# Per-quad scratch memset on GpSimd in the gather loops of layers 2 and 3, with its own buffer and semaphore

A Trainium2 kernel in raw Bass, reviewed for correctness before it was run.

## The reference

~~~python
import numpy as np
import jax
import jax.numpy as jnp
def _softmax(x, axis=-1):
    return jax.nn.softmax(x, axis=axis)
def _gelu(x):
    return jax.nn.gelu(x, approximate=True)
def _silu(x):
    return jax.nn.silu(x)
def _sigmoid(x):
    return jax.nn.sigmoid(x)
def _layernorm(x, axis=-1, eps=1e-05):
    m = jnp.mean(x, axis=axis, keepdims=True)
    v = jnp.var(x, axis=axis, keepdims=True)
    return (x - m) / jnp.sqrt(v + eps)
def _scatter_add(tgt, idx, src, axis=0):
    return tgt.at[idx].add(src)
def _segment_sum(src, seg, n):
    return jax.ops.segment_sum(src, seg, n)
kernel_name = 'mk_gnn_preln_d4_gnn_r32_447097'
def setup_inputs(seed: int=0):
    np.random.seed(seed)
    _w = jnp.asarray
    def _rec_inputs():
        import jax
        import jax.numpy as jnp
        _gk = jax.random.key(seed)
        x = -0.000202 + 1 * jax.random.normal(jax.random.fold_in(_gk, 1), (3125, 128), jnp.float32)
        src = jax.random.randint(jax.random.fold_in(_gk, 2), (100000,), 0, 3125, jnp.int32)
        dst = jnp.minimum((3125 * jax.random.uniform(jax.random.fold_in(_gk, 3), (100000,)) ** 2.0).astype(jnp.int32), 99999)
        _o = jnp.argsort(dst, stable=True)
        src = src[_o]
        dst = dst[_o]
        edge_attr_32 = 0.000196303 + 1.00016 * jax.random.normal(jax.random.fold_in(_gk, 12), (100000, 32), jnp.float32)
        edge_type_8 = jax.random.randint(jax.random.fold_in(_gk, 14), (100000,), 0, 8, jnp.int32)
        edge_weight = jax.random.uniform(jax.random.fold_in(_gk, 15), (100000,), jnp.float32, 0.0, 0.999999)
        return (x, src, dst, edge_attr_32, edge_type_8, edge_weight)
    x, src, dst, edge_attr_32, edge_type_8, edge_weight = _rec_inputs()
    def _L0_gnn_setup():
        import jax, jax.numpy as jnp
        import numpy as np
        N, F, H, E = (50000, 128, 128, 25000)
        BN_EPS = 1e-05
        key = jax.random.key(seed)
        k1, k2, k3, k4, k5, k6 = jax.random.split(key, 6)
        return {'feature': jax.random.normal(k1, (N, F), dtype=jnp.float32), 'weight': jax.random.normal(k2, (F, H), dtype=jnp.float32) * (1.0 / np.sqrt(H)), 'bias': jax.random.normal(k3, (H,), dtype=jnp.float32) * (1.0 / np.sqrt(H)), 'bn_gamma': jnp.ones((H,), dtype=jnp.float32), 'bn_beta': jnp.zeros((H,), dtype=jnp.float32), 'edge_weight': jax.random.uniform(k4, (E,), dtype=jnp.float32), 'edge_row': jax.random.randint(k5, (E,), 0, N, dtype=jnp.int32), 'edge_col': jax.random.randint(k6, (E,), 0, N, dtype=jnp.int32)}
    _L0_gnn_all = _L0_gnn_setup()
    _L0_gnn_in = {k: v for k, v in _L0_gnn_all.items() if k in ('weight', 'bias', 'bn_gamma', 'bn_beta')}
    del _L0_gnn_all
    def _L1_gnn_setup():
        import jax, jax.numpy as jnp
        import numpy as np
        N_NODES = 50000
        N_EDGES = 25000
        IN_FEAT = 128
        OUT_FEAT = 128
        NUM_REL = 8
        key = jax.random.key(seed)
        k_h, k_w, k_s, k_d, k_r = jax.random.split(key, 5)
        h = jax.random.normal(k_h, (N_NODES, IN_FEAT), dtype=jnp.float32)
        gain = float(np.sqrt(2.0))
        bound = gain * float(np.sqrt(6.0 / (IN_FEAT + OUT_FEAT)))
        weight = jax.random.uniform(k_w, (NUM_REL, IN_FEAT, OUT_FEAT), dtype=jnp.float32, minval=-bound, maxval=bound)
        src = jax.random.randint(k_s, (N_EDGES,), 0, N_NODES, dtype=jnp.int64)
        dst = jax.random.randint(k_d, (N_EDGES,), 0, N_NODES, dtype=jnp.int64)
        rel = jax.random.randint(k_r, (N_EDGES,), 0, NUM_REL, dtype=jnp.int64)
        return {'h': h, 'weight': weight, 'src': src, 'dst': dst, 'rel': rel}
    _L1_gnn_all = _L1_gnn_setup()
    _L1_gnn_in = {k: v for k, v in _L1_gnn_all.items() if k in ('weight',)}
    del _L1_gnn_all
    def _L2_gnn_setup():
        import jax, jax.numpy as jnp
        import numpy as np
        N_NODES = 50000
        N_EDGES = 18750
        CHANNELS = 128
        HEADS = 8
        key = jax.random.key(seed)
        k1, k2, k3 = jax.random.split(key, 3)
        x = jax.random.normal(k1, (N_NODES, CHANNELS), dtype=jnp.float32)
        edge_index = jax.random.randint(k2, (2, N_EDGES), 0, N_NODES, dtype=jnp.int32)
        att = jax.random.normal(k3, (HEADS, 2 * (CHANNELS // HEADS)), dtype=jnp.float32)
        return {'x': x, 'edge_index': edge_index, 'att': att}
    _L2_gnn_all = _L2_gnn_setup()
    _L2_gnn_in = {k: v for k, v in _L2_gnn_all.items() if k in ('att',)}
    del _L2_gnn_all
    def _L3_gnn_setup():
        import jax, jax.numpy as jnp
        import numpy as np
        N_NODES = 50000
        N_EDGES = 25000
        IN_F = 128
        OUT_F = 128
        HEADS = 8
        HEAD_DIM = OUT_F // HEADS
        EDGE_F = 32
        key = jax.random.key(seed)
        ks = jax.random.split(key, 14)
        s = lambda fan_in: 1.0 / np.sqrt(fan_in)
        return {'node_features': jax.random.normal(ks[0], (N_NODES, IN_F), jnp.float32), 'edge_index': jax.random.randint(ks[1], (2, N_EDGES), 0, N_NODES, jnp.int64), 'edge_features': jax.random.normal(ks[2], (N_EDGES, EDGE_F), jnp.float32), 'Wq': jax.random.uniform(ks[3], (IN_F, OUT_F), jnp.float32, -s(IN_F), s(IN_F)), 'bq': jnp.zeros((OUT_F,), jnp.float32), 'Wk': jax.random.uniform(ks[4], (IN_F, OUT_F), jnp.float32, -s(IN_F), s(IN_F)), 'bk': jnp.zeros((OUT_F,), jnp.float32), 'Wv': jax.random.uniform(ks[5], (IN_F, OUT_F), jnp.float32, -s(IN_F), s(IN_F)), 'bv': jnp.zeros((OUT_F,), jnp.float32), 'We': jax.random.uniform(ks[6], (EDGE_F, HEADS), jnp.float32, -s(EDGE_F), s(EDGE_F)), 'be': jnp.zeros((HEADS,), jnp.float32), 'Wo': jax.random.uniform(ks[7], (OUT_F, OUT_F), jnp.float32, -s(OUT_F), s(OUT_F)), 'bo': jnp.zeros((OUT_F,), jnp.float32)}
    _L3_gnn_all = _L3_gnn_setup()
    _L3_gnn_in = {k: v for k, v in _L3_gnn_all.items() if k in ('Wq', 'bq', 'Wk', 'bk', 'Wv', 'bv', 'We', 'be', 'Wo', 'bo')}
    del _L3_gnn_all
    return {'x': x, 'src': src, 'dst': dst, 'edge_attr_32': edge_attr_32, 'edge_type_8': edge_type_8, 'edge_weight': edge_weight, 'L0_gnn_weight': _L0_gnn_in['weight'], 'L0_gnn_bias': _L0_gnn_in['bias'], 'L0_gnn_bn_gamma': _L0_gnn_in['bn_gamma'], 'L0_gnn_bn_beta': _L0_gnn_in['bn_beta'], 'L1_gnn_weight': _L1_gnn_in['weight'], 'L2_gnn_att': _L2_gnn_in['att'], 'L3_gnn_Wq': _L3_gnn_in['Wq'], 'L3_gnn_bq': _L3_gnn_in['bq'], 'L3_gnn_Wk': _L3_gnn_in['Wk'], 'L3_gnn_bk': _L3_gnn_in['bk'], 'L3_gnn_Wv': _L3_gnn_in['Wv'], 'L3_gnn_bv': _L3_gnn_in['bv'], 'L3_gnn_We': _L3_gnn_in['We'], 'L3_gnn_be': _L3_gnn_in['be'], 'L3_gnn_Wo': _L3_gnn_in['Wo'], 'L3_gnn_bo': _L3_gnn_in['bo']}
def reference(x, src, dst, edge_attr_32, edge_type_8, edge_weight, L0_gnn_weight, L0_gnn_bias, L0_gnn_bn_gamma, L0_gnn_bn_beta, L1_gnn_weight, L2_gnn_att, L3_gnn_Wq, L3_gnn_bq, L3_gnn_Wk, L3_gnn_bk, L3_gnn_Wv, L3_gnn_bv, L3_gnn_We, L3_gnn_be, L3_gnn_Wo, L3_gnn_bo):
    import jax
    import jax.numpy as jnp
    def _L0_gnn_ref(feature, weight, bias, bn_gamma, bn_beta, edge_weight, edge_row, edge_col):
        import jax, jax.numpy as jnp
        import numpy as np
        N, F, H, E = (50000, 128, 128, 25000)
        BN_EPS = 1e-05
        xw = feature @ weight
        msgs = edge_weight[:, None] * xw[edge_col]
        agg = jax.ops.segment_sum(msgs, edge_row, num_segments=feature.shape[0])
        new_feature = agg + bias
        mean = jnp.mean(new_feature, axis=0)
        var = jnp.var(new_feature, axis=0)
        new_feature = (new_feature - mean) * jax.lax.rsqrt(var + BN_EPS) * bn_gamma + bn_beta
        new_feature = jax.nn.relu(new_feature)
        return feature + new_feature
    def _L1_gnn_ref(h, weight, src, dst, rel):
        import jax, jax.numpy as jnp
        import numpy as np
        N_NODES = 50000
        N_EDGES = 25000
        IN_FEAT = 128
        OUT_FEAT = 128
        NUM_REL = 8
        n_nodes = h.shape[0]
        hw = jnp.einsum('ni,rio->nro', h, weight)
        msg = hw[src, rel]
        out = jax.ops.segment_sum(msg, dst, num_segments=n_nodes)
        return out
    def _L2_gnn_ref(x, edge_index, att):
        import jax, jax.numpy as jnp
        import numpy as np
        N_NODES = 50000
        N_EDGES = 18750
        CHANNELS = 128
        HEADS = 8
        src, dst = (edge_index[0], edge_index[1])
        n = x.shape[0]
        h = att.shape[0]
        d = att.shape[1] // 2
        x_src = x[src].reshape(-1, h, d)
        x_dst = x[dst].reshape(-1, h, d)
        a_src, a_dst = (att[:, :d], att[:, d:])
        alpha = jnp.einsum('ehd,hd->eh', x_src, a_src) + jnp.einsum('ehd,hd->eh', x_dst, a_dst)
        alpha = jnp.where(alpha >= 0, alpha, 0.2 * alpha)
        seg_max = jax.ops.segment_max(alpha, dst, num_segments=n)
        seg_max = jnp.maximum(seg_max, 0.0)
        alpha = jnp.exp(alpha - seg_max[dst])
        seg_sum = jax.ops.segment_sum(alpha, dst, num_segments=n)
        alpha = alpha / jnp.maximum(seg_sum[dst], 1e-10)
        weighted = x_src * alpha[..., None]
        out = jax.ops.segment_sum(weighted, dst, num_segments=n)
        return out.reshape(n, -1)
    def _L3_gnn_ref(node_features, edge_index, edge_features, Wq, bq, Wk, bk, Wv, bv, We, be, Wo, bo):
        import jax, jax.numpy as jnp
        import numpy as np
        N_NODES = 50000
        N_EDGES = 25000
        IN_F = 128
        OUT_F = 128
        HEADS = 8
        HEAD_DIM = OUT_F // HEADS
        EDGE_F = 32
        n_nodes = node_features.shape[0]
        n_edges = edge_index.shape[1]
        sources, targets = (edge_index[0], edge_index[1])
        scale = HEAD_DIM ** (-0.5)
        Q = (node_features @ Wq + bq).reshape(n_nodes, HEADS, HEAD_DIM)
        K = (node_features @ Wk + bk).reshape(n_nodes, HEADS, HEAD_DIM)
        V = (node_features @ Wv + bv).reshape(n_nodes, HEADS, HEAD_DIM)
        Q_t = Q[targets]
        K_s = K[sources]
        V_s = V[sources]
        scores = jnp.sum(Q_t * K_s, axis=-1) * scale
        scores = scores + (edge_features @ We + be)
        max_s = jax.ops.segment_max(scores, targets, num_segments=n_nodes)
        scores = scores - max_s[targets]
        exp_s = jnp.exp(scores)
        denom = jax.ops.segment_sum(exp_s, targets, num_segments=n_nodes) + 1e-10
        probs = exp_s / denom[targets]
        weighted_V = probs[:, :, None] * V_s
        aggregated = jax.ops.segment_sum(weighted_V.reshape(n_edges, -1), targets, num_segments=n_nodes)
        return aggregated @ Wo + bo
    edge_index = jnp.stack([src, dst])
    h = jnp.maximum(_layernorm(x, axis=-1), 0.0)
    x = x + _L0_gnn_ref(h, L0_gnn_weight, L0_gnn_bias, L0_gnn_bn_gamma, L0_gnn_bn_beta, edge_weight, src, dst)
    h = jnp.maximum(_layernorm(x, axis=-1), 0.0)
    x = x + _L1_gnn_ref(h, L1_gnn_weight, src, dst, edge_type_8)
    h = jnp.maximum(_layernorm(x, axis=-1), 0.0)
    x = x + _L2_gnn_ref(h, edge_index, L2_gnn_att)
    h = jnp.maximum(_layernorm(x, axis=-1), 0.0)
    x = x + _L3_gnn_ref(h, edge_index, edge_attr_32, L3_gnn_Wq, L3_gnn_bq, L3_gnn_Wk, L3_gnn_bk, L3_gnn_Wv, L3_gnn_bv, L3_gnn_We, L3_gnn_be, L3_gnn_Wo, L3_gnn_bo)
    return x
_drawn_inputs = setup_inputs
def setup_inputs(seed=0):
    import zlib
    import numpy as np
    out = dict(_drawn_inputs(seed))
    spreads = {'L0_gnn_bn_gamma': (1.0, 0.2),
     'L0_gnn_bn_beta': (0.0, 0.1),
     'L3_gnn_bq': (0.0, 0.8),
     'L3_gnn_bk': (0.0, 0.8),
     'L3_gnn_bv': (0.0, 0.8),
     'L3_gnn_be': (0.0, 0.8),
     'L3_gnn_bo': (0.0, 0.8)}
    factors = {'edge_attr_32': 8.0,
     'L0_gnn_bias': 8.0,
     'L3_gnn_Wq': 8.0,
     'L3_gnn_Wk': 8.0,
     'L3_gnn_Wv': 3.835,
     'L3_gnn_We': 8.0,
     'L3_gnn_Wo': 3.94}
    for name, (base, spread) in spreads.items():
        noise = np.random.default_rng([zlib.crc32(name.encode()), seed]).standard_normal(out[name].shape)
        drawn = base * np.exp(spread * noise) if base else spread * noise
        out[name] = jnp.asarray(drawn.astype(out[name].dtype))
    for name, factor in factors.items():
        out[name] = (out[name] * factor).astype(out[name].dtype)
    return out
~~~

## The kernel before

This version passed the check below.

Parts that the change does not touch are left out, as marked.

~~~python
import concourse.bass as bass
from concourse import mybir
from contextlib import ExitStack
F32 = mybir.dt.float32
BF16 = mybir.dt.bfloat16
I32 = mybir.dt.int32
ALU = mybir.AluOpType
ACT = mybir.ActivationFunctionType
AXX = mybir.AxisListType.X
ENG = mybir.EngineType
P = 128
N = 3125
F = 128
E = 100000
EF = 32
NREL = 8
HEADS = 8
HD = F // HEADS
NB = -(-N // P)
NBX = NB + 1
NLAST = N - (NB - 1) * P
NLAST16 = 48
EP = 125
EP16 = 112
EC = E // EP
REC = 16
D_, S_, T_, W_, POS_, EE_ = 0, 1, 2, 3, 4, 8
NKEY = 64
PADKEY = NKEY * NKEY - 1
BODY = 16
QUAD = 4
HALF = 8
T = -(-(E // P + 1 + NB) // BODY) * BODY
BODIES = T // BODY
FL = P + 1
CE = BODIES * FL
BIG = 1e30
LN_EPS = 1e-5
ATT = 16
ATT_BUFS = 5
ATT_STEPS = 2 * ATT_BUFS
ATT_ROUNDS = EC // ATT // ATT_STEPS
GROUPS = P * EC // P
MG_T = E // P
TC = -(-T // P)
MSG = F + 1
NQ = T // QUAD
NH = T // HALF
T_FULL = -(-(E // P + 1 + NB - 1) // HALF) * HALF
NQ_FULL = T_FULL // QUAD
NH_FULL = T_FULL // HALF
RING = 6
SPAN = RING * HALF
QUADS = SPAN // QUAD
DEEP = 4
HOTS = 6
TURNED = 5
TURN_AHEAD = 3
ENDS = 6
AHEAD = 3
ROUNDS = T // SPAN
CHUNKS = SPAN // BODY
SETS = -(-BODIES // QUAD)
N_BASES = BODIES * (QUAD + 1)
REL_BUFS = 7
OHT = 4
P_CUT = 100
HALVES_A = -(-(P_CUT * EC // P + NB - 1) // HALF)
HALVES_B = -(-((E - P_CUT * EC) // P + NB) // HALF)
TM_A, TM_B = HALVES_A * HALF, HALVES_B * HALF
TM = TM_A + TM_B
NQ_A = -(-(P_CUT * EC // P + NB) // QUAD)
NQ_B = NQ_FULL - NQ_A
STAGES = 2
SUM_LAG = 4
B_COL = 256
ORDER = [q for a in range(NQ_A) for q in ([a] if a % 4 < 3 or a // 4 >= NQ_B else [a, NQ_A + a // 4])]
TAIL = NQ_FULL - 8
TABS = 9
KV_PARTS = (7, 7, 6, 4, 1)
SET_AT = 4
END_AT = SET_AT + 4 * SETS + 4
N_FIRST = 1 + QUAD
N_CONSTS = 5 + 7 + 1 + 2 * HEADS
PLACES = P * TM
assert P_CUT * EC % P == 0 and HALVES_A % 2 == 0 and sorted(ORDER) == list(range(NQ_FULL)) and B_COL >= BODIES * 5
assert EP * EC == E and EC % (2 * ATT * ATT_BUFS) == 0 and NB % 2 == 1 and T * REC * 4 <= 56 * 1024
assert SPAN * 2 * F + QUAD * F + 2 * QUAD * HEADS <= T * REC and SPAN * (F + 1) + AHEAD * HALF + (TURNED + HOTS) * QUAD * F + STAGES * QUAD * (F + 1) <= T * REC and ROUNDS * SPAN == T and RING % 2 == RING % AHEAD == 0
assert BODY * HEADS == P and CHUNKS == 3
def gnn(nc, a, out):
    ctx = ExitStack()
    with ctx:
        def sb(name, shape, dt=F32):
            return ctx.enter_context(nc.sbuf_tensor(name, shape, dt))
        def sem(name):
            return ctx.enter_context(nc.semaphore(name))
        def dram(name, shape, dt=F32):
            return nc.dram_tensor(name, shape, dt, kind="Internal").ap()
        rec = dram("rec", [P * EC, REC])
        rec2 = dram("rec2", [P * EC, REC])
        msgs_all = dram("msgs", [2 * PLACES, MSG])
        msgs = msgs_all[0:PLACES, :]
        turned_all = dram("turned_all", [NQ_FULL, P, QUAD * P])
        late_msgs = dram("late_msgs", [NQ_B, P, QUAD * MSG])
        rel_table = dram("rel_table", [NB * P * NREL, F])
        gat_table = dram("gat_table", [NB * P, F + HEADS])
        kv_table = dram("kv_table", [NB * P, 2 * F])
        work = sb("work", [P, T * REC])
        scores = sb("scores", [P, T * HEADS])
        flags = sb("flags", [P, CE + 1], BF16)
        X = sb("X", [P, NB, F])
        nodes = sb("nodes", [P, NBX, F])
        acc = sb("acc", [P, NBX, F + HEADS])
        arena = sb("arena", [P, AHEAD * HALF * P + 5 * T])
        dst_local = sb("dst_local", [P, T + BODY])
        block_lo = sb("block_lo", [P, T])
        maps = sb("maps", [P, T], I32)
        idx_a = sb("idx_a", [P, T + BODY], I32)
        idx_b = sb("idx_b", [P, T + BODY], I32)
        idx_ring = sb("idx_ring", [P, SPAN], I32)
        ident_w = sb("ident_w", [P, P + 2 * HEADS])
        node_no_i = sb("node_no_i", [P, 1], I32)
        node_no = sb("node_no", [P, 1])
        ones = sb("ones", [P, P])
        lower = sb("lower", [P, P])
        iota = sb("iota", [P, P])
        iota_i = sb("iota_i", [P, P], I32)
        thr = sb("thr", [P, NKEY])
        head_mask = sb("head_mask", [P, HEADS])
        att_col = sb("att_col", [P, 2])
        att_blk = sb("att_blk", [P, 2 * HEADS])
        s_dst = sb("s_dst", [P, NBX, HEADS])
        we_blk = sb("we_blk", [P, QUAD * HEADS])
        be = sb("be", [P, HEADS])
        attr = sb("attr", [P, ATT_BUFS, ATT, EF])
        w0 = sb("w0", [P, F])
        w_rel = sb("w_rel", [P, NREL, F])
        wqkv = sb("wqkv", [P, 3, F])
        wo = sb("wo", [P, F])
        vecs = sb("vecs", [P, 7, F])
        hT = sb("hT", [P, 2, F])
        col = sb("col", [P, 8, NB])
        stats = sb("stats", [P, NB, 6])
        cum = sb("cum", [P, 2, 28])
        tot = sb("tot", [P, NKEY])
        totc = sb("totc", [P, NKEY])
        base = sb("base", [P, NKEY])
        below = sb("below", [NBX, 6])
        rounded = sb("rounded", [NBX, 4], I32)
        rounded_f = sb("rounded_f", [NBX, 4])
        n_tiles = sb("n_tiles", [NBX, 3])
        first_tile = sb("first_tile", [NBX, 3])
        end_tile = sb("end_tile", [NBX, 3])
        shift = sb("shift", [NBX, 1])
        bounds = sb("bounds", [NBX, 6])
        some = sb("some", [NBX, 1])
        phase = sb("phase", [P, 2])
        diag = sb("diag", [NBX, 6, NBX])
        group_f = sb("group_f", [P, TC])
        group_i = sb("group_i", [P, TC], I32)
        gap = sb("gap", [P, 4, 2 * NB])
        gap_i = sb("gap_i", [P, 3, 2 * NB], I32)
        nxt = sb("nxt", [P, 2], I32)
        flag = sb("flag", [P, 1], I32)
        vio = sb("vio", [P, 4])
        bn = sb("bn", [P, 4, F])
        tile_sel = sb("tile_sel", [P, BODY])
        nil = sb("nil", [P, 2 * (F + HEADS)], BF16)
        head_sel = sb("head_sel", [P, HEADS])
        banks = ctx.enter_context(nc.psum_tensor("banks", [P, 8, QUAD * P], F32))
        psA = banks[:, 0:4, :].rearrange("p b (a c) -> p (b a) c", c=256)
        psT = banks[:, 4:6, :].rearrange("p b (q c) -> p b q c", c=P)
        psG = banks[:, 6:8, :].rearrange("p b (q c) -> p b q c", c=P)
        block_sums = banks[:, 0:7, :].rearrange("p b (q c) -> p (b q) c", c=P)
        N_OH = AHEAD * HALF * P
        onehot = arena[:, 0:N_OH].rearrange("p (a b c) -> p a b c", a=AHEAD, c=P)
        fields = arena[:, N_OH:N_OH + 5 * T].rearrange("p (a t) -> p a t", a=5)
        onehot_t = onehot[:, 2, :, :].rearrange("p (a b) c -> p a b c", b=QUAD)
        flat_acc_0 = acc[:, :, :].rearrange("p b f -> p (b f)")
        recs = work[:, 0:EC * REC].rearrange("p (c w) -> p c w", w=REC)
        H = work[:, 0:NB * F].rearrange("p (b f) -> p b f", f=F)
        H2 = work[:, NB * F:2 * NB * F].rearrange("p (b f) -> p b f", f=F)
        sc_t = scores[:, :].rearrange("p (t h) -> p t h", h=HEADS)
        msg_ring = work[:, 0:SPAN * MSG].rearrange("p (s w) -> p s w", w=MSG)
        seq0 = SPAN * MSG + AHEAD * HALF
        msg_seq = work[:, seq0:seq0 + SPAN * MSG].rearrange("p (i s f) -> p i s f", i=RING, f=MSG)
        group_rows = [work[:, c * P * REC:(c + 1) * P * REC] for c in range(TC - 1)] + [
            attr[:, :, :, :].rearrange("p a b c -> p (a b c)")[:, 0:P * REC]]
        src_lo = flags[:, 0:2 * T].bitcast(F32)
        src_lo_b = flags[:, 2 * T:2 * T + 2 * TM_B].bitcast(F32)
        src_f = fields[:, 1, :]
        weight = fields[:, 3, :]
        src_local = work[:, SPAN * MSG:SPAN * MSG + AHEAD * HALF]
        oht0 = SPAN * MSG + AHEAD * HALF
        onehot_tq = work[:, oht0:oht0 + TURNED * QUAD * P].rearrange("p (r q c) -> p r q c", q=QUAD, c=P)
        ohq0 = oht0 + TURNED * QUAD * P
        onehot_q = work[:, ohq0:ohq0 + HOTS * QUAD * P].rearrange("p (r q c) -> p r q c", q=QUAD, c=P)
        stage0 = ohq0 + HOTS * QUAD * P
        stage = work[:, stage0:stage0 + STAGES * QUAD * MSG].rearrange("p (r s w) -> p r s w", r=STAGES, w=MSG)
        quad_bank = [psA[:, 2 * i:2 * i + 2, :].rearrange("p a (b c) -> p (a b) c", c=P) for i in range(4)]
        ps_turn = [psT[:, 0, :, :], psT[:, 1, :, :], quad_bank[0], quad_bank[1]]
        ps_got = [psG[:, 0, :, :], psG[:, 1, :, :], quad_bank[2], quad_bank[3]]
        row_ring = work[:, 0:SPAN * F].rearrange("p (s w) -> p s w", w=F)
        gat_ring = work[:, 0:SPAN * (F + HEADS)].rearrange("p (s w) -> p s w", w=F + HEADS)
        kv_ring = work[:, 0:SPAN * 2 * F].rearrange("p (s w) -> p s w", w=2 * F)
        prod = work[:, SPAN * 2 * F:SPAN * 2 * F + QUAD * F]
        raw0 = SPAN * 2 * F + QUAD * F
        raws = work[:, raw0:raw0 + 2 * QUAD * HEADS].rearrange("p (a w) -> p a w", a=2)
        span_oh = arena[:, 0:SPAN * P].rearrange("p (q j c) -> p q j c", j=QUAD, c=P)
        spare = SPAN * P
        seg_a = arena[:, spare:spare + P]
        seg_b = arena[:, spare + P:spare + 2 * P]
        turned = arena[0:HEADS, spare + 2 * P:spare + 3 * P]
        sc_ring = arena[:, spare + 3 * P:spare + 6 * P].rearrange("p (c w) -> p c w", c=CHUNKS)
        spare += 6 * P
        ends_sel = arena[:, spare:spare + 2 * BODY].rearrange("p (a t) -> p a t", a=2)
        ends_in = arena[0:HEADS, spare + 2 * BODY:spare + 4 * BODY].rearrange("p (a t) -> p a t", a=2)
        carry = arena[0:HEADS, spare + 4 * BODY:spare + 6 * BODY + 1]
        carry_col = arena[:, spare + 6 * BODY + 2:spare + 6 * BODY + 4]
        rescale = arena[0:HEADS, spare + 6 * BODY + 4:spare + 6 * BODY + 7]
        flat_attr = attr[:, :, :, :].rearrange("p a b c -> p (a b c)")
        oht_ring = [flat_attr[:, 0:QUAD * P], flat_attr[:, QUAD * P:2 * QUAD * P],
                    w_rel[:, 0:QUAD, :].rearrange("p q c -> p (q c)"),
                    w_rel[:, QUAD:2 * QUAD, :].rearrange("p q c -> p (q c)")]
        carry_exp = flat_attr[0:HEADS, 2 * QUAD * P:2 * QUAD * P + 2 * P].rearrange("p (a k) -> p a k", a=2)
        links = [flat_attr[0:HEADS, 1280 + i * T // 2:1280 + (i + 1) * T // 2].bitcast(BF16) for i in range(3)]
        first_local = flat_attr[0:HEADS, 1280 + 3 * T // 2:1280 + 3 * T // 2 + BODIES]
        turn_bank = psA[:, 0:2, :].rearrange("p a b -> p (a b)")
        ex_bank = turn_bank[:, P:P + 2 * QUAD * HEADS]
        link_bank = psA[:, 2:4, :].rearrange("p a b -> p (a b)")
        sum_sets = banks[:, 2:8, :].rearrange("p b (a c) -> p (b a) c", c=256)
        quad_bases = maps[:, 0:N_BASES].rearrange("p (c v) -> p c v", v=QUAD + 1)
        scan_in = [onehot[:, 0, 4 * i:4 * i + 4, :] for i in range(2)]
        scan_id = [onehot[:, 1, 4 * i:4 * i + 4, :] for i in range(2)]
        ids_row = [onehot[0:HEADS, 2, :, :].rearrange("p a b -> p (a b)")[:, 0:T],
                   onehot[0:HEADS, 0, :, :].rearrange("p a b -> p (a b)")[:, 0:T]]
        same_row = [onehot[0:HEADS, 1, :, :].rearrange("p a b -> p (a b)")[:, 0:T],
                    flat_acc_0[0:HEADS, T:2 * T]]
        rel_oh = arena[:, N_OH:N_OH + REL_BUFS * QUAD * P].rearrange("p (q j c) -> p q j c", j=QUAD, c=P)
        spare_bank = banks[:, 7, :]
        rel_stage = work[:, NB * F:NB * F + TABS * NREL * F].rearrange("p (r w) -> p r w", r=TABS)
        kv_stage = work[:, 2 * NB * F:4 * NB * F].rearrange("p (b w) -> p b w", w=2 * F)
# ... lines 243 to 254 left out
        hits = hit, key_i.bitcast(F32), flat_acc[:, 0:EC]
        ranks = [psA[:, 4 * i:4 * i + 4, :].rearrange("p a b -> p (a b)")[:, 0:EC] for i in range(2)]
        unused = [hits[0], hits[1], flat_acc[:, 0:EC], flat_acc[:, 3 * T:3 * T + EC]]
        base_ps = psA[:, 2:4, :].rearrange("p a (b c) -> p (a b) c", c=P)
        ident = ident_w[:, HEADS:HEADS + P]
        place_i = acc[:, :, :].rearrange("p b f -> p (b f)")[:, 0:EC].bitcast(I32)
        sort_rec = acc[:, :, :].rearrange("p b f -> p (b f)")[:, EC:EC + HALF * REC].rearrange(
            "p (c w) -> p c w", w=REC)
        dst_id = acc[:, :, :].rearrange("p b f -> p (b f)")[:, 0:T]
        map_tmp = onehot[:, :, :, :].rearrange("p a b c -> p (a b c)")[:, 0:T]
        map_tmp2 = onehot[:, :, :, :].rearrange("p a b c -> p (a b c)")[:, T:2 * T]
        map_rhs = acc[:, :, :].rearrange("p b f -> p (b f)")[:, T:2 * T]
        tile_no = acc[:, :, :].rearrange("p b f -> p (b f)")[:, 2 * T:3 * T]
        tile_no_i = tile_no.bitcast(I32)
        place_t = acc[:, :, :].rearrange("p b f -> p (b f)")[:, 3 * T:4 * T].bitcast(I32)
        place_t2 = idx_a[:, 0:T]
        def bc(ap, n):
            return ap.rearrange("p (k o) -> p k o", o=1).to_broadcast([ap.shape[0], ap.shape[1], n])
        def rep(ap, n):
            return ap.rearrange("p (o k) -> p o k", o=1).to_broadcast([ap.shape[0], n, ap.shape[1]])
        def blocks_of(engine, row, first, n, top=NB):
            _, regs = nc.values_load_multi_w_load_instructions(
                maps[row:row + 1, bass.ds(first, n)], engines=[engine], min_val=0, max_val=top,
                skip_runtime_bounds_check_because="the tile map points to blocks 0 to NB")
            return regs
        pads_set = sem("pads_set")
        edges_in = sem("edges_in")
        first_in = sem("first_in")
        consts_in = sem("consts_in")
        x_in = sem("x_in")
        nxt_in = sem("nxt_in")
        rest_in = sem("rest_in")
        row_zero = sem("row_zero")
        work_zero = sem("work_zero")
        work_free = sem("work_free")
        iota_set = sem("iota_set")
        dve_consts = sem("dve_consts")
        attr_in = [sem(f"attr_in{i}") for i in range(ATT_BUFS)]
        attr_t = sem("attr_t")
        attr_t_sb = sem("attr_t_sb")
        attr_mm = sem("attr_mm")
        bias_put = sem("bias_put")
        counts_set = sem("counts_set")
        base_mm = sem("base_mm")
        recs_set = sem("recs_set")
        rec_out = sem("rec_out")
        flag_set = sem("flag_set")
        so_tot = sem("so_tot")
        so_base = sem("so_base")
        so_place = sem("so_place")
        so_copy = sem("so_copy")
        so_sent = sem("so_sent")
        so_pass = sem("so_pass")
        so_in = sem("so_in")
        map_col = sem("map_col")
        map_mm = sem("map_mm")
        map_set = sem("map_set")
        gap_set = sem("gap_set")
        gap_out = sem("gap_out")
        tail_out = sem("tail_out")
        group_in = [sem(f"group_in{i}") for i in range(TC)]
        group_t = sem("group_t")
        field_copy = [sem(f"field_copy{i}") for i in range(2)]
        tiles_set = sem("tiles_set")
        quad_out = [sem(f"quad_out{i}") for i in range(QUADS)]
        quad_in = [sem(f"quad_in{i}") for i in range(QUADS)]
        msg_in = [sem(f"msg_in{i}") for i in range(RING)]
        oh_rdy = sem("oh_rdy")
        tr_done = sem("tr_done")
        oht_rdy = sem("oht_rdy")
        got = sem("got")
        pool_turns = sem("pool_turns")
        quad_rdy = sem("quad_rdy")
        stage_rdy = sem("stage_rdy")
        stage_out = [sem(f"stage_out{i}") for i in range(STAGES)]
        reload_ok = sem("reload_ok")
        prod_rdy = sem("prod_rdy")
        sum_rdy = sem("sum_rdy")
        agg = sem("agg")
        added = sem("added")
        acc_used = sem("acc_used")
        links_set = sem("links_set")
        sums_done = sem("sums_done")
        wgt_rdy = sem("wgt_rdy")
        ex_rdy = sem("ex_rdy")
        ex_copied = sem("ex_copied")
        ids_wide = sem("ids_wide")
        ids_turned = sem("ids_turned")
        ids_copied = sem("ids_copied")
        tile_ends = sem("tile_ends")
        ends_copied = sem("ends_copied")
        tile_ends_rdy = sem("tile_ends_rdy")
        sc_turned = sem("sc_turned")
        ends_rdy = sem("ends_rdy")
        ends_mm = sem("ends_mm")
        carry_rdy = sem("carry_rdy")
        carry_mm = sem("carry_mm")
        diff_rdy = sem("diff_rdy")
        diff_turned = sem("diff_turned")
        rescale_exp = sem("rescale_exp")
        rescale_rdy = sem("rescale_rdy")
        rescale_turned = sem("rescale_turned")
        scaled = sem("scaled")
        src_sub = sem("src_sub")
        apart_rdy = sem("apart_rdy")
        centred = sem("centred")
        squared = sem("squared")
        ln_var = sem("ln_var")
        ln_sd = sem("ln_sd")
        ln_rs = sem("ln_rs")
        h_blk = sem("h_blk")
        h_rdy = sem("h_rdy")
        h_t = sem("h_t")
        h_t_sb = sem("h_t_sb")
        h_mm = sem("h_mm")
        h_out = sem("h_out")
        h_out_act = sem("h_out_act")
        tab_out = [sem(f"tab_out{i}") for i in range(TABS)]
        msgs_done = sem("msgs_done")
        bn_in = sem("bn_in")
        bn_mm = sem("bn_mm")
        bn_var = sem("bn_var")
        bn_sd = sem("bn_sd")
        out_done = sem("out_done")
        block = ctx.enter_context(nc.Block())
        at_agg = {"0b": 0, "1": TM, "2": TM + T_FULL, "3": TM + 2 * T_FULL}
        at_added = {"2": 2 * HALF, "3": T_FULL + 4 * HALF}
        at_quad = {"2": NQ_A, "3": NQ_A + NQ_FULL}
        at_got = {"2": NQ_FULL, "3": 2 * NQ_FULL}
        at_oh = {"0a": 0, "0b": NQ_FULL, "1": NQ_FULL + TM // HALF, "2": 2 * NQ_FULL + TM // HALF,
                 "3": 3 * NQ_FULL + TM // HALF}
        put_turned = [len(range(i, NQ_FULL, TURNED)) if i < TURNED else 0 for i in range(RING)]
        seq_in = [put_turned[i] + len(range(i, TM // HALF, RING)) for i in range(RING)]
        oht_turns = [len(range(i, NQ_FULL, OHT)) for i in range(OHT)]
        quad_turns = [len(range(k, NQ_FULL, QUADS)) for k in range(QUADS)]
        at_in = {"1": 0, "2": 1, "3": 2}
        at_chunk = {"2": 0, "3": BODIES}
        at_scaled = {"2": 0, "3": 2 * (BODIES - 1)}
        squares_at = {"bn": 0}
        tab_late = [len(range(i, NQ_B, TABS)) for i in range(TABS)]
        tab_1 = [len(range(i, NB, TABS)) + tab_late[i] for i in range(TABS)]
        tab_2 = [k + (i < 2) for i, k in enumerate(tab_1)]
        tab_at = {1: tab_1, 2: tab_2, 3: [k + (i < len(KV_PARTS)) for i, k in enumerate(tab_2)]}
        def attr_rounds(engine, start, stop, first, second, steps=range(ATT_STEPS)):
            def round_(g):
                for i in steps:
                    first(g, i)
                    if start or i:
                        second(g, i - 1)
            if stop - start == 1:
# ... lines 405 to 450 left out
        def _(sp):
# ... lines 452 to 542 left out
            sp.wait_ge(out_done, 48)
        @block.gpsimd
        def _(pool):
            nc.gpsimd.memset(ident_w[:], 0.0).then_inc(iota_set, 1)
            nc.gpsimd.memset(lower[:], 1.0).then_inc(iota_set, 1)
            nc.gpsimd.memset(head_mask[:], 1.0).then_inc(iota_set, 1)
            nc.gpsimd.iota(iota_i[:], pattern=[[1, P]], base=0, channel_multiplier=0).then_inc(iota_set, 1)
            nc.gpsimd.iota(node_no_i[:], pattern=[[1, 1]], base=0, channel_multiplier=1).then_inc(iota_set, 1)
            nc.gpsimd.iota(tile_no_i, pattern=[[1, T]], base=0, channel_multiplier=0).then_inc(iota_set, 1)
            pool.wait_ge(iota_set, 6)
            nc.gpsimd.affine_select(out=ident_w[:], in_=ident_w[:], compare_op=ALU.not_equal, fill=1.0,
                                    base=HEADS, pattern=[[-1, P + 2 * HEADS]], channel_multiplier=1)\
                .then_inc(iota_set, 1)
            nc.gpsimd.affine_select(out=lower[:], in_=lower[:], compare_op=ALU.is_gt, fill=0.0, base=0,
                                    pattern=[[1, P]], channel_multiplier=-1).then_inc(iota_set, 1)
            nc.gpsimd.affine_select(out=head_mask[:], in_=head_mask[:], compare_op=ALU.is_ge, fill=0.0, base=0,
                                    pattern=[[-HD, HEADS]], channel_multiplier=1).then_inc(iota_set, 1)
            pool.wait_ge(iota_set, 9)
            nc.gpsimd.affine_select(out=head_mask[:], in_=head_mask[:], compare_op=ALU.is_ge, fill=0.0,
                                    base=HD - 1, pattern=[[HD, HEADS]], channel_multiplier=-1)\
                .then_inc(iota_set, 1)
            nc.gpsimd.memset(bn[:, :, :], 0.0).then_inc(row_zero, 1)
            pool.wait_ge(work_free, 1)
            pool.wait_ge(h_t, NB)
            nc.gpsimd.memset(recs[:, :, POS_ + 1:REC], 0.0).then_inc(work_zero, 1)
            pool.wait_ge(row_zero, 1)
            pool.wait_ge(gap_set, 1)
            for b in range(2 * NB):
                nc.gpsimd.indirect_dma_start(
                    msgs, bass.IndirectOffsetOnAxis(ap=gap_i[:, 0, b:b + 1], axis=0),
                    bn[:, :, :].rearrange("p a f -> p (a f)")[:, 0:MSG], None,
                    bounds_check=PLACES - 1, oob_is_err=False).then_inc(gap_out, 16)
            pool.wait_ge(flag_set, 1)
            unsorted = pool.value_load(flag[0:1, 0:1], min_val=0, max_val=1)
            with pool.If(unsorted):
                pool.wait_ge(rec_out, 16)
                for n, target in enumerate((rec2, rec)):
                    pool.wait_ge(so_place, n + 1)
                    c0, s0 = n * 2 * (EC // HALF), n * 16 * HALF * (EC // HALF)
                    with pool.Fori(0, EC // HALF) as g:
                        nc.gpsimd.tensor_copy(sort_rec, recs[:, bass.ds(g * HALF, HALF), :]).then_inc(so_copy, 1)
                        nc.gpsimd.tensor_copy(idx_ring[:, 0:HALF], place_i[:, bass.ds(g * HALF, HALF)])\
                            .then_inc(so_copy, 1)
                        pool.wait_ge(so_copy, g * 2 + (c0 + 2))
                        pool.sem_inc(pool_turns, 1)
                        for j in range(HALF):
                            nc.gpsimd.indirect_dma_start(
                                target, bass.IndirectOffsetOnAxis(ap=idx_ring[:, j:j + 1], axis=0),
                                sort_rec[:, j, :], None, bounds_check=P * EC - 1, oob_is_err=False)\
                                .then_inc(so_sent, 16)
                        pool.wait_ge(so_sent, g * (16 * HALF) + (s0 + 16 * HALF))
                    pool.sem_inc(so_pass, 1)
            with pool.Else():
                pool.sem_inc(reload_ok, 1)
            pool.wait_ge(rec_out, 16)
            pool.wait_ge(map_set, 1)
            for c in range(TC):
                k = min(P, T - c * P)
                nc.gpsimd.indirect_dma_start(
                    group_rows[c][0:k, :], None, rec.rearrange("(g e) w -> g (e w)", e=P),
                    bass.IndirectOffsetOnAxis(ap=group_i[0:k, c:c + 1], axis=0),
                    bounds_check=GROUPS - 1, oob_is_err=False).then_inc(group_in[c], 16)
            pool.wait_ge(gap_out, 16 * 2 * NB)
            for first, top in ((P_CUT * EC // P, TM_A), (TM_A + (E - P_CUT * EC) // P, TM)):
                pool.dma_start(msgs.rearrange("(p t) w -> p t w", t=TM)[:, first:top, :],
                               rep(bn[:, :, :].rearrange("p a f -> p (a f)")[:, 0:MSG], top - first)).then_inc(tail_out, 16)
            pool.wait_ge(tail_out, 32)
            for q in range(NQ_FULL):
                if q < NQ_A:
                    pool.wait_ge(quad_rdy, q + 1)
                else:
                    late_wait(pool, q)
                    if halves_due(q):
                        pool.wait_ge(agg, at_agg["0b"] + HALF * halves_due(q))
                for t in range(QUAD * q, QUAD * (q + 1)):
                    nc.gpsimd.indirect_dma_start(
                        msgs_all, bass.IndirectOffsetOnAxis(ap=idx_a[:, t:t + 1], axis=0),
                        msg_ring[:, t % SPAN, :], None).then_inc(quad_out[q % QUADS], 16)
            for k in range(QUADS):
                pool.wait_ge(quad_out[k], 16 * QUAD * quad_turns[k])
            pool.sem_inc(msgs_done, 1)
            pool.sem_inc(reload_ok, 1)
            pool.wait_ge(bn_in, 1)
            for i in range(TABS):
                pool.wait_ge(tab_out[i], 16 * tab_at[1][i])
            for q in range(NQ_FULL):
                if q >= QUADS:
                    pool.wait_ge(agg, at_agg["1"] + QUAD * (q + 1) - SPAN)
                for t in range(QUAD * q, QUAD * (q + 1)):
                    nc.gpsimd.indirect_dma_start(
                        row_ring[:, t % SPAN, :], None, rel_table,
                        bass.IndirectOffsetOnAxis(ap=idx_b[:, t:t + 1], axis=0)).then_inc(quad_in[q % QUADS], 16)
            for n, table, ring in ((2, gat_table, gat_ring), (3, kv_table, kv_ring)):
                if n == 2:
                    pool.wait_ge(links_set, 1)
                else:
                    pool.wait_ge(acc_used, 1)
                nc.gpsimd.memset(acc[:, :, :], 0.0).then_inc(added, 2 * HALF)
                for i in range(TABS):
                    pool.wait_ge(tab_out[i], 16 * tab_at[n][i])
                for q in range(NQ_FULL):
                    if q >= QUADS:
                        pool.wait_ge(agg, at_agg[f"{n}"] + QUAD * (q + 1) - SPAN)
                    for t in range(QUAD * q, QUAD * (q + 1)):
                        nc.gpsimd.indirect_dma_start(
                            ring[:, t % SPAN, :], None, table,
                            bass.IndirectOffsetOnAxis(ap=idx_a[:, t:t + 1], axis=0)).then_inc(quad_in[q % QUADS], 16)
        @block.scalar
        def _(act):
            act.dma_start(X[:, 0:NB - 1, :], a["x"][0:(NB - 1) * P, :].rearrange("(b p) f -> p b f", p=P))\
                .then_inc(x_in, 16)
            act.wait_ge(pads_set, 2)
            for rows in (slice(0, NLAST16), slice(NLAST16, NLAST)):
                act.dma_start(X[rows, NB - 1, :], a["x"][(NB - 1) * P:N, :][rows, :]).then_inc(x_in, 16)
            act.dma_start(w0[:], a["L0_gnn_weight"]).then_inc(first_in, 16)
            for i in range(QUAD):
                act.dma_start(we_blk[EF * i:EF * (i + 1), HEADS * i:HEADS * (i + 1)], a["L3_gnn_We"])\
                    .then_inc(first_in, 16)
            def load(dst, src):
                act.dma_start(dst, src).then_inc(consts_in, 16)
            def load_consts():
                load(w_rel[:], a["L1_gnn_weight"].rearrange("r i o -> i r o"))
                for i, n in enumerate(("Wq", "Wk", "Wv")):
                    load(wqkv[:, i, :], a["L3_gnn_" + n])
                load(wo[:], a["L3_gnn_Wo"])
                for i, n in enumerate(("L0_gnn_bias", "L0_gnn_bn_gamma", "L0_gnn_bn_beta",
                                       "L3_gnn_bq", "L3_gnn_bk", "L3_gnn_bv", "L3_gnn_bo")):
                    load(vecs[:, i, :], a[n].rearrange("(o n) -> o n", o=1).to_broadcast([P, F]))
                load(be[:], a["L3_gnn_be"].rearrange("(o n) -> o n", o=1).to_broadcast([P, HEADS]))
                for h in range(HEADS):
                    for i in range(2):
                        load(att_col[HD * h:HD * (h + 1), i:i + 1],
                             a["L2_gnn_att"][h, HD * i:HD * (i + 1)].rearrange("(n o) -> n o", o=1))
            def squares(at):
                for i in range(2):
                    act.wait_ge(centred, at + i + 1)
                    nc.scalar.activation(H2[:, nodes_part(i), :], H[:, nodes_part(i), :], ACT.Square)\
                        .then_inc(squared, 1)
            def std(n):
                act.wait_ge(ln_var, n)
                nc.scalar.activation(col[:, 4, :], col[:, 3, :], ACT.Sqrt).then_inc(ln_sd, 1)
            def norm(n, b):
                if b in early:
                    if b == 0:
                        act.wait_ge(ln_rs, n + 1)
                    nc.scalar.activation(H[:, b, :], X[:, b, :], ACT.Relu, bias=col[:, 6, b:b + 1],
                                         scale=col[:, 5, b:b + 1]).then_inc(h_blk, 1)
            def transpose_out(n, b):
                act.wait_ge(h_t, n * NB + b + 1)
                nc.scalar.activation(hT[:, b % 2, :], psT[:, b % 2, 0, :], ACT.Copy).then_inc(h_t_sb, 1)
            def soft_out(n, ex):
                ph = f"{n}"
                def apart(q):
                    if q >= QUADS:
                        act.wait_ge(agg, at_agg[ph] + QUAD * (q + 1 - QUADS))
                    for t in range(QUAD * q, QUAD * q + QUAD):
                        ins = nc.scalar.activation(span_oh[:, q % QUADS, t % QUAD, :], iota[:, :], ACT.Abs,
                                                   bias=dst_local[:, t:t + 1], scale=-1.0)
                    ins.then_inc(apart_rdy, 1)
                def together(q):
                    act.wait_ge(apart_rdy, (n - 1) * NQ_FULL + q + 1)
                    nc.scalar.activation(span_oh[:, q % QUADS, :, :], span_oh[:, q % QUADS, :, :], ACT.Relu,
                                         bias=ones[:, 0:1], scale=-1.0).then_inc(oh_rdy, 1)
                def body(i, k, q, linking):
                    done = at_chunk[ph] + i
                    if linking and k == 3:
                        act.wait_ge(diff_turned, done)
                        nc.scalar.activation(ex((i - 1) % CHUNKS),
                                             link_bank[:, 64:64 + P].rearrange("p (t h) -> p t h", h=HEADS),
                                             ACT.Exp, scale=-1.0).then_inc(ex_rdy, 1)
                    if q + 3 < NQ_FULL:
                        apart(q + 3)
                    if q + 3 < NQ_FULL:
                        together(q + 3)
                    if k == 1 and i > 1 and 4 * (i - 2) + 2 < NQ_FULL:
                        act.wait_ge(ex_rdy, done - 1)
# ... lines 719 to 743 left out
            def attr_out(g, i):
                act.wait_ge(attr_t, g * ATT_STEPS + (i + 1))
                if not isinstance(g, int) or i >= 2:
                    act.wait_ge(attr_mm, g * ATT_STEPS + (i - 1))
                nc.scalar.activation(onehot_t[:, i % 2, :, 0:EP], psT[:, i % 2, :, 0:EP], ACT.Copy)\
# ... lines 749 to 1107 left out
        def _(dve):
            V = nc.vector
# ... lines 1110 to 1668 left out
_INS = ["x", "src", "dst", "edge_attr_32", "edge_type_8", "edge_weight", "L0_gnn_weight", "L0_gnn_bias",
        "L0_gnn_bn_gamma", "L0_gnn_bn_beta", "L1_gnn_weight", "L2_gnn_att", "L3_gnn_Wq", "L3_gnn_bq",
        "L3_gnn_Wk", "L3_gnn_bk", "L3_gnn_Wv", "L3_gnn_bv", "L3_gnn_We", "L3_gnn_be", "L3_gnn_Wo", "L3_gnn_bo"]
def kernel(**inputs):
# ... lines 1673 to 1677 left out
    for name in _INS:
        arr = np.ascontiguousarray(inputs[name])
        arrays[f"in_{name}"] = arr
        args[name] = nc.dram_tensor(f"in_{name}", arr.shape, mybir.dt.from_np(arr.dtype), kind="ExternalInput").ap()
    out = nc.dram_tensor("out_x", (N, F), F32, kind="ExternalOutput").ap()
# ... lines 1683 to 1686 left out
~~~

## The change

The change adds a 400-column fp32 scratch tile and has GpSimd clear it once per quad in the gather loops of layers 2 and 3, just before the four indirect gathers of that quad. This puts a fixed piece of extra GpSimd work into each of the 202 quads per layer, so the effect of Pool-side load on the gather pipeline can be seen. A dedicated semaphore orders each clear behind the previous one, and the data path of the layers is left as it was.

~~~diff
--- before.py
+++ after.py
@@ -71,8 +71,9 @@
 TM = TM_A + TM_B
 NQ_A = -(-(P_CUT * EC // P + NB) // QUAD)
 NQ_B = NQ_FULL - NQ_A
 STAGES = 2
+SCRAP = 400
 SUM_LAG = 4
 B_COL = 256
 ORDER = [q for a in range(NQ_A) for q in ([a] if a % 4 < 3 or a // 4 >= NQ_B else [a, NQ_A + a // 4])]
 TAIL = NQ_FULL - 8
@@ -166,8 +167,9 @@
         bn = sb("bn", [P, 4, F])
         tile_sel = sb("tile_sel", [P, BODY])
         nil = sb("nil", [P, 2 * (F + HEADS)], BF16)
         head_sel = sb("head_sel", [P, HEADS])
+        scrap = sb("scrap", [P, SCRAP])
         banks = ctx.enter_context(nc.psum_tensor("banks", [P, 8, QUAD * P], F32))
         psA = banks[:, 0:4, :].rearrange("p b (a c) -> p (b a) c", c=256)
         psT = banks[:, 4:6, :].rearrange("p b (q c) -> p b q c", c=P)
         psG = banks[:, 6:8, :].rearrange("p b (q c) -> p b q c", c=P)
@@ -323,8 +325,9 @@
         tr_done = sem("tr_done")
         oht_rdy = sem("oht_rdy")
         got = sem("got")
         pool_turns = sem("pool_turns")
+        scrap_set = sem("scrap_set")
         quad_rdy = sem("quad_rdy")
         stage_rdy = sem("stage_rdy")
         stage_out = [sem(f"stage_out{i}") for i in range(STAGES)]
         reload_ok = sem("reload_ok")
@@ -642,8 +645,11 @@
                     pool.wait_ge(tab_out[i], 16 * tab_at[n][i])
                 for q in range(NQ_FULL):
                     if q >= QUADS:
                         pool.wait_ge(agg, at_agg[f"{n}"] + QUAD * (q + 1) - SPAN)
+                    if n > 2 or q:
+                        pool.wait_ge(scrap_set, (n - 2) * NQ_FULL + q)
+                    nc.gpsimd.memset(scrap[:], 0.0).then_inc(scrap_set, 1)
                     for t in range(QUAD * q, QUAD * (q + 1)):
                         nc.gpsimd.indirect_dma_start(
                             ring[:, t % SPAN, :], None, table,
                             bass.IndirectOffsetOnAxis(ap=idx_a[:, t:t + 1], axis=0)).then_inc(quad_in[q % QUADS], 16)
~~~

## The check

The check is the build for the chip, then a run in the instruction-level simulator with its race detector on. The run must end, and the outputs must be finite and agree with the reference within bounds. The ways it can end:

A. it passes
B. a data race: two accesses to the same memory (SBUF, PSUM or DRAM) that nothing orders, a PSUM bank conflict among them
C. a semaphore race: a wait that different increments can meet, or an increment or clear that is not ordered with a wait and can change what the wait sees
D. deadlock or hang: instructions wait on each other for ever, whether the build finds the cycle, the simulator stops, or the run times out
E. NaN or inf turns up in an output or on the way
F. wrong values: finite, but they differ from the reference by more than the check allows
G. a read of memory that was never written or still holds another tile's data, or an access out of bounds
H. the build refuses the kernel: no space, an operand or instruction that the hardware rules do not allow, or a check of the builder such as low-precision accumulation
I. the chip stops the program with an error

## The review, before the run

**Constants.** NB = 25, EC = 800, T = 816, T_FULL = 808, NQ_FULL = 202, SPAN = 48, QUADS = 12.

**Order of the scratch writes.** `scrap` has one writer, `nc.gpsimd.memset(scrap[:], 0.0).then_inc(scrap_set, 1)`, and no reader in the diff. The only possible conflict is one memset against the next on the same engine. Each is preceded by `pool.wait_ge(scrap_set, (n - 2) * NQ_FULL + q)`, skipped only for n = 2, q = 0, when nothing has been written.

**Counts of `scrap_set`.**
- n = 2, q = 1 waits for 1, and q = 201 waits for 201.
- After layer 2 the total is 202.
- n = 3, q = 0 waits for 3 − 2 = 1 times 202, which is 202. The last wait is 403 and the final total is 404.
- Every wait equals the number of memsets already issued, so each can be met and each requires all of them. At most one increment is pending, and only Pool increments or waits. There is no ambiguous wait and no cycle.

**Existing ring protection.** `pool.wait_ge(agg, at_agg[f"{n}"] + QUAD * (q + 1) - SPAN)` still precedes the gathers in Pool's program order. The new wait and memset sit between it and the DMAs, which only delays issue. `quad_in[q % QUADS]` increments are unchanged: four gathers of 16 per quad. No other engine waits on `scrap_set`, so no consumer's arithmetic moves.

**Deadlock.** The new wait depends only on an earlier Pool memset, which needs nothing from another engine. The SBUF port that GpSimd shares with VectorE can delay a memset but creates no semaphore dependency.

**Latent races through timing.** Pool becomes slower by a few hundred nanoseconds per quad. Consumers wait on `quad_in`, and ring reuse waits on `agg`, so the order comes from semaphores and not from speed.

**Aliasing.** `scrap` is a separate `sb(...)` tensor held open by the same ExitStack. It is not a view of `work`, `arena` or `attr`, so it cannot overlap the ring buffers. It is allocated after `head_sel` and before PSUM, so earlier tensors keep their places.

**SBUF space, the place that deserves the least trust.** Bytes per partition of the large tensors:
- `work` 52224, `scores` 26112, `flags` 13160
- `X` 12800, `nodes` 13312, `acc` 14144, `arena` 28608
- `dst_local`, `idx_a`, `idx_b` 3328 each; `block_lo`, `maps` 3264 each
- `attr` 10240, `w_rel` 4096, `vecs` 3584, `bn` 2048

With all the small tensors the old total is about 209872 bytes. `scrap` adds 1600, giving about 211472. Rounding every tensor up to 32 bytes adds about 400, giving 211872.

The Trainium skill's page "SBUF — State Buffer" gives about 208 KiB usable per partition on trn2 after the descriptor scratch, which is 212992. Roughly 1.1 KiB remains. The elided lines would need to allocate more than that for the build to refuse. `hit` and `key_i` cannot be new 3200-byte tensors, because the old kernel would not have fitted with them.

**Semaphores.** The visible list has 146, lists included, and becomes 147. The skill states 256 per core. Builder reservations are not visible, but 146 built before.

**Operands.** An fp32 memset of [128, 400] on GpSimd into SBUF is ordinary, and `bn` and `acc` are already cleared this way. No PSUM is touched.

**Values and uninitialised reads.** No result depends on `scrap`, so numerics equal those of the passing version. The tables, indices and `acc` zeroing are untouched.

**Run length.** There are 404 extra memsets of 400 columns, well under a millisecond of device time, so a timeout is unlikely.

Chances: A 90%, B 2%, C 1%, D 1%, E 0.5%, F 0.5%, G 0.5%, H 4%, I 0.5%.

Forecast: A

## The result

The version passed the check. It also gave the right result on a Trainium2 chip.

## An earlier try

An earlier version of this change failed with a data race:

~~~text
RaceCondition: Single-core race (core 0)
WRITE(scrap) without proper synchronization with prior op WRITE(scrap) which is Pool instruction #885, but this WRITE is only synchronized with Pool instructions through #17.
Prior Instruction I-4769 :  PL Memset wait:S[tab_out8]>=96 out=[dt.float32@scrap_set:[[400, 128], [1, 400]]] mode=Const constant=0 
Current Instruction I-4782 :  PL Memset out=[dt.float32@scrap_set:[[400, 128], [1, 400]]] mode=Const constant=0 
~~~

From that version to this one:

~~~diff
--- before.py
+++ after.py
@@ -320,18 +320,19 @@
         tiles_set = sem("tiles_set")
         quad_out = [sem(f"quad_out{i}") for i in range(QUADS)]
         quad_in = [sem(f"quad_in{i}") for i in range(QUADS)]
         msg_in = [sem(f"msg_in{i}") for i in range(RING)]
         oh_rdy = sem("oh_rdy")
         tr_done = sem("tr_done")
         oht_rdy = sem("oht_rdy")
         got = sem("got")
         pool_turns = sem("pool_turns")
+        scrap_set = sem("scrap_set")
         quad_rdy = sem("quad_rdy")
         stage_rdy = sem("stage_rdy")
         stage_out = [sem(f"stage_out{i}") for i in range(STAGES)]
         reload_ok = sem("reload_ok")
         prod_rdy = sem("prod_rdy")
         sum_rdy = sem("sum_rdy")
         agg = sem("agg")
         added = sem("added")
         acc_used = sem("acc_used")
@@ -624,35 +625,36 @@
                 pool.wait_ge(quad_out[k], 16 * QUAD * quad_turns[k])
             pool.sem_inc(msgs_done, 1)
             pool.sem_inc(reload_ok, 1)
             pool.wait_ge(bn_in, 1)
             for i in range(TABS):
                 pool.wait_ge(tab_out[i], 16 * tab_at[1][i])
             for q in range(NQ_FULL):
                 if q >= QUADS:
                     pool.wait_ge(agg, at_agg["1"] + QUAD * (q + 1) - SPAN)
-                nc.gpsimd.memset(scrap[:], 0.0)
                 for t in range(QUAD * q, QUAD * (q + 1)):
                     nc.gpsimd.indirect_dma_start(
                         row_ring[:, t % SPAN, :], None, rel_table,
                         bass.IndirectOffsetOnAxis(ap=idx_b[:, t:t + 1], axis=0)).then_inc(quad_in[q % QUADS], 16)
             for n, table, ring in ((2, gat_table, gat_ring), (3, kv_table, kv_ring)):
                 if n == 2:
                     pool.wait_ge(links_set, 1)
                 else:
                     pool.wait_ge(acc_used, 1)
                 nc.gpsimd.memset(acc[:, :, :], 0.0).then_inc(added, 2 * HALF)
                 for i in range(TABS):
                     pool.wait_ge(tab_out[i], 16 * tab_at[n][i])
                 for q in range(NQ_FULL):
                     if q >= QUADS:
                         pool.wait_ge(agg, at_agg[f"{n}"] + QUAD * (q + 1) - SPAN)
-                    nc.gpsimd.memset(scrap[:], 0.0)
+                    if n > 2 or q:
+                        pool.wait_ge(scrap_set, (n - 2) * NQ_FULL + q)
+                    nc.gpsimd.memset(scrap[:], 0.0).then_inc(scrap_set, 1)
                     for t in range(QUAD * q, QUAD * (q + 1)):
                         nc.gpsimd.indirect_dma_start(
                             ring[:, t % SPAN, :], None, table,
                             bass.IndirectOffsetOnAxis(ap=idx_a[:, t:t + 1], axis=0)).then_inc(quad_in[q % QUADS], 16)
         @block.scalar
         def _(act):
             act.dma_start(X[:, 0:NB - 1, :], a["x"][0:(NB - 1) * P, :].rearrange("(b p) f -> p b f", p=P))\
                 .then_inc(x_in, 16)
             act.wait_ge(pads_set, 2)
~~~

## Which parts matter

Each of these was run through the same check:

- the change without its part at lines 646 to 646 (from `for t in range(QUAD * q, QUAD * (q + 1)):`) of the kernel before: passed the check

## Why

The only new memory is `scrap`, with one writer, `nc.gpsimd.memset(scrap[:], 0.0).then_inc(scrap_set, 1)`, and no reader in the change. What needed ordering was one memset against the next on the same engine.

**Why program order did not count.** The earlier try issued the memsets in the same queue order with no semaphore. The race detector refused it: a `WRITE(scrap)` followed a `WRITE(scrap)` that was Pool instruction #885, while the later write was "only synchronized with Pool instructions through #17".

The prior instruction carries `wait:S[tab_out8]>=96`, so it is the first memset of a gather loop. The value does not say which layer. With NQ_B = 39, `tab_late[8]` is 4; the 25 node blocks add 2, giving 6 and 16 × 6 = 96. `tab_2` and entry 3 of `tab_at` leave index 8 unchanged, so all three layers wait for 96 there. The report may therefore concern the layer 1 loop, whose memset this version drops. The gathers between the two memsets gave no order either.

**What orders them now.** Before each memset stands `pool.wait_ge(scrap_set, (n - 2) * NQ_FULL + q)`.
- The first memset, n = 2 and q = 0, has no wait on `scrap_set` and needs none.
- In layer 2, trip q waits for q, the number of memsets already issued.
- Layer 3 begins with a wait for 202, all of layer 2, and ends with a wait for 403. The final count is 404.

Because each wait asks for every earlier increment, at most one memset is outstanding when the next is considered. No other engine raises or waits on `scrap_set`, so no different increment can satisfy a wait.

**Slips to avoid here (none was run).**
- Leaving out the `(n - 2) * NQ_FULL` term would make the layer 3 waits at most 201. The count reaches 202 with the memsets of layer 2 alone, so they would no longer order the layer 3 memsets.
- Writing `if q:` as the guard would leave the first layer 3 memset without its own wait on the last one of layer 2.
- Adding one to the threshold would put the wait in front of the very memset that raises the count to that value. Pool would wait for its own later instruction and stop.

**The gather pipeline.** The ring guard `pool.wait_ge(agg, at_agg[f"{n}"] + QUAD * (q + 1) - SPAN)` still precedes the gathers, and the `quad_in` increments are unchanged. The memset only delays issue, and the rings are guarded by counts.

**Space and limits.** `scrap` adds 1600 bytes per partition and one semaphore. The build accepted both.

**What the runs do not settle.** The run with the part at line 646 removed passed, but that part holds the wait and the memset together, so it says nothing about the wait alone. The earlier try differs from this version in two ways: it also had a memset in the layer 1 loop, and it lacked the semaphore. A version with layers 2 and 3 only and no semaphore was not run. The same code pattern suggests the same report, but that is an inference. Nothing shown gives the time the memsets add.

## On a chip

A right result was reported on a Trainium2 chip, but it cannot confirm the ordering of the memsets: the code writes the same zeros each time and never reads `scrap`, so an unordered pair would leave the output the same. The Trainium skill's page "GPSIMD Engine Reference" says consecutive Pool instructions are not a barrier between the Q7 cores; the hazard it describes is a read of partitions that a different core wrote. Each core here writes its own partitions in both memsets, so the page does not show that this pair could go wrong on the chip. The order that the race detector asked for comes from the semaphore in the code. The cost of the extra Pool work on the chip is not shown.

## The review in hindsight

The forecast was right. The deciding step was naming the one possible conflict, "one memset against the next on the same engine", and then checking the thresholds across the layer boundary: 201 at the end of layer 2, 202 at the start of layer 3, 403 at the end.

That is the conflict the earlier try was refused for, so the review looked in the right place. It could have said more plainly that queue order on Pool would probably not have been accepted without the wait, since that would make the semaphore necessary rather than tidy.

The space estimate named as least trusted left about 1.1 KiB, with lines left out of the listing; the build has since settled that it fits. The remark that Pool slows by "a few hundred nanoseconds per quad" rests on no measurement, but the verdict does not depend on it.

## What to carry to other kernels

When a buffer is written repeatedly by one engine other than TensorE, even with the same constant and no reader, check that a wait or an explicit drain orders each write behind the one before: here the race detector refused the version that relied on Pool's queue order. When the semaphore runs on through an outer loop, count the threshold from the total of all earlier trips, and check it at the first trip of each later pass. A correct output on a chip does not test the order of writes that nothing reads.
